# A change to a kernel

A Trainium2 kernel in raw Bass. Each change is traced through the code before it is run; then its result is given, and at the end why.

## The inputs

From the reference program:

~~~python
kernel_name = 'mk_conv_preact_d4_conv_nhwc128_46fb7a'
~~~

The reference program's inputs, by name, type and shape:

~~~text
x: float32 [16, 64, 64, 128]
L0_conv_w_qkv: float32 [128, 384]
L0_conv_w_out: float32 [128, 128]
L0_conv_b_out: float32 [128]
L0_conv_g_ln: float32 [128]
L0_conv_b_ln: float32 [128]
L1_conv_w1: float32 [128, 128, 16, 2]
L1_conv_w2: float32 [128, 128, 16, 2]
L1_conv_ff_w0: float32 [128, 512]
L1_conv_ff_b0: float32 [512]
L1_conv_ff_w1: float32 [512, 128]
L1_conv_ff_b1: float32 [128]
L1_conv_ln_g: float32 [128]
L1_conv_ln_b: float32 [128]
L2_conv_in_proj_w: float32 [512, 128]
L2_conv_conv_w: float32 [256, 1, 3, 3]
L2_conv_conv_b: float32 [256]
L2_conv_x_proj_w: float32 [4, 40, 256]
L2_conv_dt_proj_w: float32 [4, 256, 8]
L2_conv_dt_proj_b: float32 [4, 256]
L2_conv_A_logs: float32 [1024, 16]
L2_conv_Ds: float32 [1024]
L2_conv_norm_g: float32 [256]
L2_conv_norm_b: float32 [256]
L2_conv_out_proj_w: float32 [128, 256]
L3_conv_w1: float32 [4, 32, 32]
L3_conv_dw: float32 [3, 3, 1, 128]
L3_conv_in_proj_w: float32 [256, 128]
L3_conv_conv1d_w: float32 [128, 3]
L3_conv_conv1d_b: float32 [128]
L3_conv_x_proj_w: float32 [24, 128]
L3_conv_dt_proj_w: float32 [128, 8]
L3_conv_dt_proj_b: float32 [128]
L3_conv_A_log: float32 [128, 8]
L3_conv_D_param: float32 [128]
L3_conv_out_proj_w: float32 [128, 128]
L3_conv_gamma: float32 [128]
L3_conv_beta: float32 [128]
L3_conv_w2: float32 [4, 32, 32]
L3_conv_wout: float32 [4, 32, 32]
~~~

## The kernel

This version passes the check below. Parts that the changes do not touch are left out, as marked.

~~~python
import numpy as np
import concourse.bass as bass
from concourse import mybir
from contextlib import ExitStack
LAYERS = 4
P = 128
HW = 64
L = HW * HW
NT = 512
NCH = L // NT
ROWS = NT // HW
PW = HW + 2
MODES = 16
HEADS, DH = 4, 32
KDIR = 4
SN = 16
SN3 = 8
RANK = 8
GROUPS = 32
def shape_constants():
# ... lines 21 to 39 left out
    m1 = np.zeros((P, 1)); m1[32:96] = -1
    m2 = np.zeros((P, 1)); m2[64:96] = -1
    return np.concatenate([eye, cen, ones, grp, head, fw.reshape(P, 64), fh.reshape(P, 64),
                           fi.reshape(P, 256), onehot, m1, m2], 1).astype(f)
CONST_COLS = {}
# ... lines 45 to 50 left out
def program(nc, x_in, consts, d, out):
# ... lines 52 to 56 left out
    with ctx:
        def sb(name, cols, dt=fp32):
# ... lines 59 to 69 left out
        BIG1 = sb("BIG1", 2 * L + 8)
        BIG2 = sb("BIG2", 2 * L)
        WORK = sb("WORK", 15360)
        CST = sb("CST", NCONST)
# ... lines 74 to 76 left out
        XP2 = sb("XP2", KDIR * 2 * 104); DTW2 = sb("DTW2", KDIR * 2 * P)
        DTB2 = sb("DTB2", KDIR * 2); AN2 = sb("AN2", KDIR * 2 * SN)
        TAP3 = sb("TAP3", 9 * P); TAPU3 = sb("TAPU3", 3 * P)
        WZ3 = sb("WZ3", P); XP3 = sb("XP3", 104); DTW3 = sb("DTW3", P); DTB3 = sb("DTB3", 1)
        AN3 = sb("AN3", SN3); WO3 = sb("WO3", P); W23 = sb("W23", P); WOUT3 = sb("WOUT3", P)
        SEL = sb("SEL", 32 * P, bf16)
        VEC = sb("VEC", 40)
        SM = sb("SM", 32)
        GST = sb("GST", NCH * 6)
        HST2 = sb("HST2", 2 * SN); HST3 = sb("HST3", SN3)
# ... lines 87 to 89 left out
        vec = {n: VEC[:, i:i + 1] for i, n in enumerate(names)}
        vcol = {n: i for i, n in enumerate(names)}
        cst = {n: CST[:, a:b] for n, (a, b) in CONST_COLS.items()}
        EYE = cst["eye"]
        PS = ctx.enter_context(nc.psum_tensor("PS", [P, 8, NT], fp32))
        def bank(i):
            return PS[:, i, :]
        XNF = XN[:, 0:L]
# ... lines 98 to 103 left out
        def ch(j, w=NT):
            return slice(j * w, (j + 1) * w)
        KC = BIG1[:, 0:L]
        KT = BIG1[:, L:2 * L]
        VT = WORK[:, 0:L]
        QT = WORK[:, L:2 * L]
        QC = WORK[:, 2 * L:3 * L]
# ... lines 111 to 113 left out
        T0 = 3 * L
        SQ = [WORK[:, T0 + NT * i:T0 + NT * (i + 1)] for i in range(2)]
        RS = [WORK[:, T0 + NT * i:T0 + NT * (i + 1)] for i in (2, 3)]
        LV = WORK[:, T0 + 4 * NT:T0 + 5 * NT]
        SPEC = BIG2[:, :].rearrange("p (x y r o) -> p x y r o", x=2, y=MODES, r=2)
        HF = BIG1[:, 0:L]
        XT = [WORK[:, NT * i:NT * (i + 1)] for i in range(2)]
        S1 = [a.rearrange("p (y b m) -> p y b m", y=MODES, b=3)
              for a in (BIG1[:, L:L + 3 * 1024], WORK[:, 1024:4096])]
        FS = [WORK[:, L + 2048 * i:L + 2048 * (i + 1)] for i in range(2)]
        FT = [WORK[:, 2 * L + 2048 * i:2 * L + 2048 * (i + 1)] for i in range(2)]
# ... lines 125 to 133 stand in the diff
                    at_col[0] += n
                    return WORK[:, at_col[0] - n:at_col[0]]
                s.A = [XN[:, w * i:w * (i + 1)] for i in range(4)]
                order = [n % 5 for n in range(15)] + [5] if states == 16 else list(range(states))
# ... lines 138 to 151 stand in the diff
                s.dt_raw = sample_sem(tag + "_dt_raw")
                s.softplus = sample_sem(tag + "_softplus")
                s.dt_steps = sample_sem(tag + "_dt_steps")
                s.dt_made = sample_sem(tag + "_dt_made")
                s.du_ready = sample_sem(tag + "_du_ready")
                s.b_bcast = sample_sem(tag + "_b_bcast")
                s.b_copied = sample_sem(tag + "_b_copied")
                s.c_bcast = sample_sem(tag + "_c_bcast")
                s.decay = sample_sem(tag + "_decay")
                s.drive = sample_sem(tag + "_drive")
                s.scanned = sample_sem(tag + "_scanned")
                s.carried = sample_sem(tag + "_carried")
# ... lines 164 to 169 stand in the diff
                    return v.rearrange("p (d l) -> p d l", l=L)[:, :, bass.ds(pos * NT, NT)]
                return v.rearrange("p (d h w) -> p d w h", h=HW, w=HW)[:, :, bass.ds(pos * ROWS, ROWS), :]
            def like(s, ap, k):
                if k % 2 == 0:
                    return ap.rearrange("p (d l) -> p d l", l=NT)
                return ap.rearrange("p (d w h) -> p d w h", w=ROWS, h=HW)
            def position(s, k, c):
                return c if k < 2 else c * -1 + (NCH - 1)
            def chunks(s, e, body):
# ... lines 179 to 191 stand in the diff
                return
            e.wait_ge(s, v)
        BD1, WU3 = BIG1[:, 2 * P:3 * P], BIG1[:, 3 * P:4 * P]
        Z2 = BIG1[:, :2 * L].rearrange("p (d l) -> p d l", l=L)
        Y2 = BIG2[:, :].rearrange("p (d l) -> p d l", l=L)
        Q2 = [WORK[:, 1024 * i:1024 * (i + 1)].rearrange("p (d l) -> p d l", l=NT) for i in range(2)]
        R2 = [WORK[:, 2048 + NT * i:2048 + NT * (i + 1)] for i in range(2)]
        LV2 = WORK[:, 3072:3584]
# ... lines 200 to 205 stand in the diff
        act_setup = sem("act_setup"); pe_setup = sem("pe_setup"); vec_ready = sem("vec_ready")
        sample_done = sem("sample_done"); next_sample = sem("next_sample")
        x_loaded = sample_sem("x_loaded"); spec_loaded = sample_sem("spec_loaded"); x_stored = sample_sem("x_stored")
# ... lines 209 to 230 left out
        c3_done = sample_sem("c3_done"); c3_act = sample_sem("c3_act"); u3_proj = sample_sem("u3_proj")
        u3_act = sample_sem("u3_act"); g3_gated = sample_sem("g3_gated"); g3_fused = sample_sem("g3_fused")
        g3_out = sample_sem("g3_out"); pad3 = sample_sem("pad3"); z3_proj = sample_sem("z3_proj"); z3_act = sample_sem("z3_act")
        block = ctx.enter_context(nc.Block())
        w3 = lambda ap, **k: ap.rearrange("p (a b) -> p a b", **k)
        XP2v = XP2[:, :].rearrange("p (k d c) -> p k d c", k=KDIR, d=2)
        LOADS = [(CST[:, :], consts), (VEC[:, 0:len(names)], d["vecs"]), (WK[:, :], d["wk"]), (WQV[:, :], d["wqv"]),
                 (WO0[:, :], d["wo0"]), (FW0[:, :], d["ffw0"]), (w3(FW1[:, :], a=4), d["ffw1"]),
                 (BIG1[:, 0:2 * P], d["inpx"]), (WZ2[:, :], d["inpz"]),
                 (TAP2[:, :], d["cw2"].partition_broadcast(P)), (WO2[:, :], d["wo2"]),
                 (DTW2[96:96 + RANK, :], d["dtw2"]), (DTB2[:, :], d["dtb2"]), (AN2[:, :], d["al2"]),
                 (TAP3[:, :], d["dw3"].partition_broadcast(P)), (WU3, d["inpu3"]), (WZ3[:, :], d["inpz3"]),
                 (TAPU3[:, :], d["cw3"].partition_broadcast(P)), (DTW3[96:96 + RANK, :], d["dtw3"]),
                 (DTB3[:, :], d["dtb3"]), (AN3[:, :], d["al3"]), (WO3[:, :], d["wo3"]), (XP3[:, 96:104], d["xdt3"])]
# ... lines 245 to 248 left out
        BLOCKS += [(XP3[:, 32 * r:32 * r + 2 * SN3], d["xbc3"]) for r in range(3)]
        NLOADS = 16 * (len(LOADS) + len(BLOCKS))
        @block.sync
        def _(e):
# ... lines 253 to 258 left out
            with e.Fori(0, B) as b:
                e.dma_start(X[:, :], x_in[bass.ds(b, 1), :, :].rearrange("o p l -> (o p) l")).then_inc(x_loaded, 16)
                e.dma_start(BIG2[:, 0:L], d["spec1"]).then_inc(spec_loaded, 16)
                e.dma_start(BIG2[:, L:2 * L], d["spec2"]).then_inc(spec_loaded, 16)
# ... lines 263 to 272 left out
        @block.gpsimd
        def _(e):
# ... lines 275 to 293 stand in the diff
                            after(e, S.du_ready, 1, k, c, 1)
# ... lines 295 to 310 stand in the diff
                nc.gpsimd.memset(XN3[:, PW - 1, :], 0.0).then_inc(frame_zero, 1)
                edge = XN[:, PW - 1:PW - 1 + (PW - 1) * PW].rearrange("p (h w) -> p h w", w=PW)[:, :, 0:2]
                e.wait_ge(frame_zero, done + 2)
                nc.gpsimd.memset(edge, 0.0).then_inc(frame_zero, 1)
            with e.Fori(0, B) as b:
                if LAYERS > 2:
                    e.wait_ge(gn_stats, 3)
                    frame(0)
                    scan(S2)
                    e.wait_ge(S2.y_taken, KDIR * NCH)
# ... lines 321 to 324 left out
                        nc.gpsimd.tensor_tensor(Y2[:, :, ch(j)], Y2[:, :, ch(j)], Z2[:, :, ch(j)], MUL).then_inc(y_gated, 1)
                if LAYERS > 3:
# ... lines 327 to 332 stand in the diff
                        e.wait_ge(z3_act, NCH)
                        nc.gpsimd.tensor_tensor(Y3[:, ch(j)], Y3[:, ch(j)], Z3[:, ch(j)], MUL).then_inc(g3_gated, 1)
# ... lines 335 to 337 left out
        def _(e):
            def mm(o, w, r, start=True, stop=True):
                return nc.tensor.matmul(o, w, r, start=start, stop=stop)
            def group_norm(layer):
                e.wait_ge(gn_stats, layer + 1)
                mm(bank(7)[:, 0:1], cst["grp"], SM[:, 0:1]).then_inc(gn_mean, 1)
                e.wait_ge(gn_var, layer + 1)
                mm(bank(7)[:, 1:2], cst["grp"], SM[:, 4:5]).then_inc(gn_gvar, 1)
                e.wait_ge(xn_ready, 2 * layer + 2)
            def tail(layer, project):
                base = NCH * min(layer, 2)
                def variance(j):
# ... lines 350 to 352 left out
                    mm(bank(2 + j % 2), cst["ones"], SQ[j % 2]).then_inc(t_var, 1)
# ... lines 354 to 360 left out
            def block0():
                for j in range(NCH):
                    if j >= 2:
                        e.wait_ge(k_copied, j - 1)
                    mm(bank(j % 2), WK[:, :], XNF[:, ch(j)]).then_inc(k_proj, 1)
# ... lines 366 to 396 left out
                mm(bank(6)[:, P:2 * P], CT, WO0[:, :]).then_inc(m2_made, 1)
# ... lines 398 to 400 left out
            def block1():
# ... lines 402 to 427 left out
                for x in range(2):
                    for q in range(4):
# ... lines 430 to 434 left out
                        for i in range(4):
                            y = 4 * q + i
                            o = bank(4 + q % 2)[:, ch(i, P)]
                            mm(o, SPEC[:, x, y, 0, :], S1[x][:, y, 1:3, :].rearrange("p b m -> p (b m)"), True, False)
                            r = mm(o, SPEC[:, x, y, 1, :], S1[x][:, y, 0:2, :].rearrange("p b m -> p (b m)"), False, True)
# ... lines 440 to 449 left out
                for x in range(2):
                    for j in range(NCH):
# ... lines 452 to 455 left out
                        for i in range(2):
                            r = mm(bank(2 + j % 2)[:, 256 * i:256 * (i + 1)], FT[x][:, ch(2 * j + i, P)], cst["fi"])
                        r.then_inc(f_inv, 1)
                e.wait_ge(f_sum, 2 * NCH)
                def hidden(j):
                    for f in range(4):
                        if j:
                            e.wait_ge((h_reluA, h_reluV)[f // 2], 2 * (j - 1) + f % 2 + 1)
                        mm(bank(4 + f), FW0[:, ch(f, P)], HF[:, ch(j)]).then_inc(h_proj, 1)
                def project(j):
# ... lines 466 to 470 left out
                    e.wait_ge(h_reluV, 2 * j + 2)
                    for f in range(4):
# ... lines 473 to 484 stand in the diff
                        .then_inc(S.rows_ready, 1)
                def steps(k, c, h):
                    after(e, S.split_cast, 4, k, c, 2)
                    if h == 0:
                        after(e, S.softplus, 6 * w, k, c, 0)
                    else:
# ... lines 491 to 504 stand in the diff
                            if n + ahead < N:
                                f(k, c, par, n + ahead)
                            elif nxt:
                                f(*nxt, 1 - par, n + ahead - N)
                        after(e, S.weighed, N, k, c, n + 1)
                        if n == 0:
                            after(e, S.y_taken, 1, k, c, 0)
# ... lines 512 to 525 stand in the diff
                bcast_c(0, 0, 0, 1)
                bcast_b(0, 0, 0, 2)
                bcast_b(0, 0, 0, 3)
                bcast_b(0, 0, 0, 4)
                S.chunks(e, body)
            def block2():
                e.wait_ge(frame_zero, 3)
                for j in range(NCH):
                    for h in range(2):
# ... lines 535 to 537 left out
                        for t in range(9):
                            r = mm(bank(c % 4), TAP2[:, 256 * t + P * h:256 * t + P * (h + 1)], xn_tap(j, t), t == 0, t == 8)
                        r.then_inc(conv_done, 1)
                e.wait_ge(conv_act, 2 * NCH)
                scan(S2)
                e.wait_ge(S2.y_taken, KDIR * NCH)
                for j in range(NCH):
                    for h in range(2):
# ... lines 546 to 549 left out
                        mm(bank(4 + h), WZ2[:, ch(h, P)], xn_mid(j)).then_inc(z_proj, 1)
                def mean(j):
                    if j >= 2:
                        e.wait_ge(y_cent, j - 1)
                    mm(bank(j % 2), cst["ones"], Y2[:, 0, ch(j)], True, False)
                    mm(bank(j % 2), cst["ones"], Y2[:, 1, ch(j)], False, True).then_inc(y_mean, 1)
                def variance(j):
# ... lines 557 to 559 left out
                    mm(bank(2 + j % 2), cst["ones"], Q2[j % 2][:, 0, :], True, False)
                    mm(bank(2 + j % 2), cst["ones"], Q2[j % 2][:, 1, :], False, True).then_inc(y_var, 1)
                def project(j):
# ... lines 563 to 565 left out
                    mm(bank(6 + j % 2), WO2[:, 0:P], Y2[:, 0, ch(j)], True, False)
                    mm(bank(6 + j % 2), WO2[:, P:2 * P], Y2[:, 1, ch(j)], False, True).then_inc(y_out, 1)
# ... lines 568 to 571 left out
                    variance(j)
                    if j:
                        project(j - 1)
# ... lines 575 to 602 stand in the diff
                    e.wait_ge(g3_gated, j + 1)
                    return mm(bank(j % 2), WO3[:, :], Y3[:, ch(j)])
                e.wait_ge(S3.y_taken, NCH)
                tail(2, project)
                for j in range(NCH):
# ... lines 608 to 610 left out
                    mm(bank(4 + j % 2), WOUT3[:, :], Y3[:, ch(j)]).then_inc(g3_out, 1)
            e.wait_ge(weights_in, NLOADS)
            e.wait_ge(vec_setup, 1)
            mm(bank(7)[:, 0:1], cst["cen"], vec["b_out"])
            mm(bank(7)[:, 1:2], cst["cen"], vec["ffb1"]).then_inc(pe_setup, 1)
            e.wait_ge(vec_ready, 1)
            with e.Fori(0, B) as b:
                for layer, run in enumerate((block0, block1, block2, block3)[:LAYERS]):
# ... lines 619 to 622 left out
        def _(e):
            chain = [0]
            chain_sem = [act_setup]
            def act(o, i, f, **k):
                return nc.scalar.activation(o, i, f, **k)
# ... lines 628 to 631 left out
            def group_norm(layer):
                e.wait_ge(gn_gvar, layer + 1)
                link(act(SM[:, 6:7], bank(7)[:, 1:2], ACT.Ln, bias=vec["eps"]))
                act(SM[:, 7:8], SM[:, 6:7], ACT.Exp, scale=-0.5).then_inc(gn_rstd, 1)
            def tail(layer, bias):
                base = NCH * layer
                def rstd(j):
# ... lines 639 to 644 left out
                    act(RS[j % 2], LV, ACT.Exp, scale=-0.5).then_inc(t_rstd, 1)
                for j in range(NCH):
# ... lines 647 to 649 left out
                    act(SQ[j % 2], bank(j % 2), ACT.Square, bias=bias).then_inc(t_sq, 1)
# ... lines 651 to 653 left out
            def block0():
                for j in range(NCH):
                    e.wait_ge(k_proj, j + 1)
                    act(KC[:, ch(j)], bank(j % 2), ACT.Copy).then_inc(k_copied, 1)
                for g in range(2 * NCH):
                    e.wait_ge(q_shifted, g + 1)
                    act(w3(VT[:, ch(g, 256)], a=2), w3(bank(2 + g % 4), a=2)[:, :, P:2 * P], ACT.Copy).then_inc(v_copied, 1)
                e.wait_ge(k_shift, 1)
                e.wait_ge(k_copied, NCH)
                act(KC, KC, ACT.Exp, bias=KMX[:, 9:10], accum_out=KMX[:, 10:11]).then_inc(k_exp, 1)
                for i in range(4):
                    e.wait_ge(q_shifted, 4 * i + 4)
                    act(QT[:, ch(i, 1024)], QT[:, ch(i, 1024)], ACT.Exp).then_inc(q_exp, 1)
                for g in range(NCH):
                    e.wait_ge(qT_made, g + 1)
                    act(QC[:, ch(g)], bank(2 + g % 2), ACT.Copy).then_inc(qT_copied, 1)
                tail(0, vec["b_out_c"])
            def block1():
                def spectra(x, q):
# ... lines 673 to 680 left out
                    act(o, ps, ACT.Copy, scale=-1.0).then_inc(f_specn, 1)
# ... lines 682 to 684 left out
                for x in range(2):
                    for q in range(4):
# ... lines 687 to 689 left out
                        act(o, w3(bank(4 + q % 2), a=8), ACT.Copy).then_inc(f_mixc, 1)
                for x in range(2):
                    for q in range(4):
                        e.wait_ge(f_mixT, 4 * x + q + 1)
                        act(FT[x][:, ch(q)], bank(q % 2), ACT.Copy).then_inc(f_mixTc, 1)
                def relu(j):
                    for f in range(2):
# ... lines 697 to 699 left out
                        act(H1[j % 2][:, ch(f)], bank(4 + f), ACT.Relu, bias=vec[f"ffb0_{f}"]).then_inc(h_reluA, 1)
                base = NCH
                def square(j):
# ... lines 703 to 705 left out
                    act(SQ[j % 2], bank(j % 2), ACT.Square, bias=vec["ffb1_c"]).then_inc(t_sq, 1)
                def rstd(j):
# ... lines 708 to 710 left out
                    link(act(LV, bank(2 + j % 2), ACT.Ln, bias=vec["eps"]))
                    if j >= 2:
                        e.wait_ge(x_added, base + j - 1)
                    act(RS[j % 2], LV, ACT.Exp, scale=-0.5).then_inc(t_rstd, 1)
                relu(0)
                for j in range(NCH):
                    if j + 1 < NCH:
                        relu(j + 1)
                    square(j)
# ... lines 720 to 737 stand in the diff
                    if part == 0:
                        after(e, S.dt_raw, w, k, c, h + 1)
                        after(e, S.dt_steps, 2 * w, k, c, 2 * h)
                        act(S.TA, bank(7 - h), ACT.Abs, bias=bias).then_inc(S.softplus, 1)
                        own(1)
                        act(S.E, S.TA, ACT.Exp, scale=-1.0).then_inc(S.softplus, 1)
                    elif part == 1:
                        own(2)
                        act(S.TA, S.E, ACT.Square, bias=vec["series"], scale=3 ** -0.5).then_inc(S.softplus, 1)
                        act(S.MK, S.E, ACT.Relu, bias=vec["edge"], scale=-1.0).then_inc(S.softplus, 1)
# ... lines 748 to 756 stand in the diff
                    act(S.Bs[n % 4], bank(4 + n % 2), ACT.Copy).then_inc(S.b_copied, 1)
                def body(k, c, par, prv, nxt):
                    for n in range(N):
                        if n + 2 < N:
# ... lines 761 to 788 stand in the diff
            def exp_and_log():
                e.preload_act_table_set("natural_log_exp_and_others")
            def block2():
                for j in range(NCH):
                    for h in range(2):
                        c = 2 * j + h
                        e.wait_ge(conv_done, c + 1)
                        act(BIG1[:, h * L + j * NT:h * L + (j + 1) * NT], bank(c % 4), ACT.Silu,
                            bias=vec[f"cb{h}"]).then_inc(conv_act, 1)
                exp_and_log()
                e.wait_ge(conv_act, 2 * NCH)
                scan(S2)
                e.wait_ge(S2.du_ready, KDIR * NCH)
                for j in range(NCH):
                    for h in range(2):
                        e.wait_ge(z_proj, 2 * j + h + 1)
                        act(Z2[:, h, ch(j)], bank(4 + h), ACT.Silu).then_inc(z_act, 1)
                exp_and_log()
# ... lines 807 to 811 left out
                def rstd(j):
# ... lines 813 to 815 left out
                    link(act(LV2, bank(2 + j % 2), ACT.Ln, bias=vec["eps"], scale=0.5))
                    if j >= 2:
                        e.wait_ge(y_norm, j - 1)
                    act(R2[j % 2], LV2, ACT.Exp, scale=-0.5).then_inc(y_rstd, 1)
                square(0)
                for j in range(NCH):
                    if j + 1 < NCH:
# ... lines 823 to 841 stand in the diff
                    e.wait_ge(t_var, base + j + 1)
                    if base + j:
                        e.wait_ge(t_rstd, base + j)
                    link(act(LV, bank(2 + j % 2), ACT.Ln, bias=vec["eps"]))
                    if j >= 2:
                        e.wait_ge(g3_fused, j - 1)
                    act(RS[j % 2], LV, ACT.Exp, scale=-0.5).then_inc(t_rstd, 1)
# ... lines 849 to 856 left out
            exp_and_log()
            e.wait_ge(weights_in, NLOADS)
            for t in (AN2, AN3):
                link(act(t[:, :], t[:, :], ACT.Exp))
                link(act(t[:, :], t[:, :], ACT.Copy, scale=-1.0))
            with e.Fori(0, B) as b:
                chain[0], chain_sem[0] = 0, act_chain
                for layer, run in enumerate((block0, block1, block2, block3)[:LAYERS]):
# ... lines 865 to 869 left out
        def _(e):
# ... lines 871 to 901 left out
            def tail(layer, bias, g, b):
                for j in range(NCH):
                    e.wait_ge(t_rstd, NCH * layer + j + 1)
                    t = RS[j % 2]
                    V.scalar_tensor_tensor(t, bank(j % 2), bias, t, ADD, MUL).then_inc(t_norm, 1)
# ... lines 907 to 909 left out
            def block0():
# ... lines 911 to 934 left out
                V.tensor_tensor(CT, bank(6)[:, 0:P], cst["head"], MUL).then_inc(ctx_masked, 1)
# ... lines 936 to 940 left out
            def block1():
# ... lines 942 to 974 left out
                def relu(j):
                    for f in range(2, 4):
# ... lines 977 to 979 left out
                        V.tensor_scalar(H1[j % 2][:, ch(f)], bank(4 + f), vec[f"ffb0_{f}"], 0.0, ADD, MAX).then_inc(h_reluV, 1)
                relu(0)
                for j in range(NCH):
# ... lines 983 to 985 left out
                    t = RS[j % 2]
                    V.scalar_tensor_tensor(t, bank(j % 2), vec["ffb1_c"], t, ADD, MUL).then_inc(t_norm, 1)
# ... lines 988 to 999 stand in the diff
                    V.scalar_tensor_tensor(S.TA, S.TA, 13.0 / 16, S.E, ADD, MUL).then_inc(S.dt_steps, 1)
# ... lines 1001 to 1006 stand in the diff
                    y = S.cols(BIG2, S.y0, k, pos)
                    if k == 0:
                        u = S.cols(BIG1, S.u0, k, pos)
                        for h in range(w):
                            dd = vec[f"Dt{h}" if w == 2 else "Dp3"]
# ... lines 1012 to 1020 left out
                def states(k, c, n):
                    after(e, S.decay, N, k, c, n + 1)
                    after(e, S.drive, N, k, c, n + 1)
                    after(e, S.carried, N, k, c, n + 1 - N)
                    q = S.Bq[n]
                    for h in range(w):
                        a, b = S.A[n % 4][:, ch(h)], q[:, ch(h)]
# ... lines 1028 to 1030 left out
                        r = V.tensor_tensor_scan(b, a, b, 0.0 if first else S.HST[:, w * n + h:w * n + h + 1], MUL, ADD)
                    r.then_inc(S.scanned, 1)
                def body(k, c, par, prv, nxt):
                    rev = k >= 2
                    for n in range(N):
                        q = S.Bq[n]
                        after(e, S.scanned, N, k, c, n + 1)
                        last = 0 if rev else NT - 1
                        ends = q.rearrange("p (d l) -> p d l", l=NT)[:, :, last]
                        if isinstance(c, int) and c == NCH - 1:
                            V.memset(S.HST[:, w * n:w * n + w], 0.0).then_inc(S.carried, 1)
                        else:
                            V.tensor_copy(S.HST[:, w * n:w * n + w], ends).then_inc(S.carried, 1)
                        if n + 1 < N:
                            states(k, c, n + 1)
                        elif nxt:
                            states(*nxt, 0)
                        after(e, S.c_bcast, N, k, c, n + 1)
                        after(e, S.carried, N, k, c, n + 1)
                        qv = q.rearrange("p (d l) -> p d l", l=NT)
                        V.tensor_tensor(qv, qv, bank(2 + n % 2).unsqueeze(1).to_broadcast([P, w, NT]), MUL)\
# ... lines 1052 to 1067 stand in the diff
            def block2():
                scan(S2)
                normalise(2, xn_again)
                e.wait_ge(S2.y_taken, KDIR * NCH)
# ... lines 1072 to 1081 left out
                for j in range(NCH):
# ... lines 1083 to 1087 left out
                    link(V.tensor_tensor(y, y, R2[j % 2].unsqueeze(1).to_broadcast([P, 2, NT]), MUL))
                    for h in range(2):
                        r = V.tensor_scalar(Y2[:, h, ch(j)], Y2[:, h, ch(j)], vec[f"ng{h}"], vec[f"nb{h}"], MUL, ADD)
                    r.then_inc(y_norm, 1)
                    if j:
# ... lines 1093 to 1098 stand in the diff
                    t = RS[j % 2]
                    V.tensor_tensor(t, bank(j % 2), t, MUL).then_inc(t_norm, 1)
                    e.wait_ge(t_norm, 2 * NCH + j + 1)
                    link(V.tensor_scalar(t, t, vec["gam3"], vec["bet3"], MUL, ADD))
                    e.wait_ge(z3_act, 2 * NCH)
# ... lines 1104 to 1114 left out
            V.tensor_copy(w3(SEL[:, :], a=32), cst["onehot"].unsqueeze(2).to_broadcast([P, 32, P]))
            for h in range(2):
                link(V.tensor_tensor(vec[f"Dt{h}"], vec[f"D{h}"], vec[f"D{h + 2}"], ADD))
                link(V.tensor_tensor(vec[f"Dt{h}"], vec[f"Dt{h}"], vec[f"D{h + 4}"], ADD))
                link(V.tensor_tensor(vec[f"Dt{h}"], vec[f"Dt{h}"], vec[f"D{h + 6}"], ADD))
            for t, wt, n in ((TAP2, BIG1[:, 0:256], 9), (TAP3, BD1, 9), (TAPU3, WU3, 3)):
# ... lines 1121 to 1123 left out
            link(V.tensor_copy(vec["b_out_c"], bank(7)[:, 0:1]))
            V.tensor_copy(vec["ffb1_c"], bank(7)[:, 1:2]).then_inc(vec_ready, 1)
            e.wait_ge(vec_ready, 1)
            with e.Fori(0, B) as b:
                chain[0], chain_sem[0] = 0, dve_chain
                for layer, run in enumerate((block0, block1, block2, block3)[:LAYERS]):
# ... lines 1130 to 1133 left out
def kernel(**inputs):
# ... lines 1135 to 1139 left out
    col = lambda v: v.reshape(P, 1)
# ... lines 1141 to 1143 left out
    cols = [a["L0_conv_b_out"], fill(0), a["L0_conv_g_ln"], a["L0_conv_b_ln"], a["L1_conv_ff_b1"], fill(0),
# ... lines 1145 to 1148 left out
    xp = a["L2_conv_x_proj_w"].reshape(KDIR, RANK + 2 * SN, 2, P).transpose(3, 0, 2, 1)
    xp3 = a["L3_conv_x_proj_w"].T
    ip2, ip3 = a["L2_conv_in_proj_w"].T, a["L3_conv_in_proj_w"].T
    halves = lambda w: w.reshape(*w.shape[:-1], 2, P)
# ... lines 1153 to 1183 left out
~~~

## The check

Each version is built for the chip and then run in the instruction-level simulator with its race detector on. The run must end, and the outputs must be finite and agree with the reference within bounds. A version can fail by a data race, a semaphore race, a deadlock, NaN or inf, wrong values, a read of memory that it has not written, or a refusal by the build. The simulator fills memory that was never written with NaN and refuses most reads of bytes that still belong to an earlier tile.

## Change 1, to the kernel above

~~~diff
--- before.py
+++ after.py
@@ -125,9 +125,10 @@
         H1 = [WORK[:, 2048 * i:2048 * (i + 1)] for i in range(2)]
         TB = [sb(f"TB{i}", NT, bf16) for i in range(2)]
         class Scan:
-            def __init__(s, tag, halves, states, dirs, at, u0, y0, xp, dtw, dtb, an, hst, d0):
-                s.tag, s.halves, s.states, s.dirs = tag, halves, states, dirs
-                (s.p_xp, s.p_c1, s.p_r1, s.p_c2, s.p_r2, s.p_c3, s.p_dt, s.p_sp, s.p_cb, s.p_sum, s.p_du) = at
+            def __init__(s, tag, halves, states, dirs, at, u0, y0, xp, dtw, dtb, an, hst):
+                s.halves, s.states, s.dirs, s.ahead = halves, states, dirs, not at
+                if at:
+                    (s.p_xp, s.p_c1, s.p_r1, s.p_c2, s.p_r2, s.p_c3, s.p_dt, s.p_sp, s.p_cb, s.p_sum, s.p_du) = at
                 w = halves * NT
                 at_col = [0]
                 def take(n):
@@ -138,14 +139,15 @@
                 bufs = [take(w) for _ in range(max(order) + 1)]
                 s.Bq = [bufs[i] for i in order]
                 s.back = [next(m for m in range(1, states + 1) if order[n - m] == order[n]) for n in range(states)]
-                s.DT = [take(w) for _ in range(2)]
-                s.DU = [take(w) for _ in range(2)]
+                s.DT = take(L) if s.ahead else [take(w) for _ in range(2)]
+                s.DU = BIG2[:, y0:y0 + L] if s.ahead else [take(w) for _ in range(2)]
+                s.TB = take(L // 2).bitcast(bf16) if s.ahead else [t[:, :] for t in TB]
                 s.Bs = [take(NT) for _ in range(4)]
                 s.R = take(NT)
                 s.LE = take(w)
                 s.TA, s.E, s.MK = (take(NT) for _ in range(3))
                 s.u0, s.y0 = u0, y0
-                s.XP, s.DTW, s.DTB, s.AN, s.HST, s.D = xp, dtw, dtb, an, hst, d0
+                s.XP, s.DTW, s.DTB, s.AN, s.HST = xp, dtw, dtb, an, hst
                 s.rows_ready = sample_sem(tag + "_rows_ready")
                 s.split_cast = sample_sem(tag + "_split_cast")
                 s.split_rest = sample_sem(tag + "_split_rest")
@@ -164,6 +166,8 @@
                 s.weighed = sample_sem(tag + "_weighed")
                 s.summed = sample_sem(tag + "_summed")
                 s.y_taken = sample_sem(tag + "_y_taken")
+            def of(s, buf, c, par):
+                return buf[:, c * NT:(c + 1) * NT] if s.ahead else buf[par]
             def cols(s, big, start, k, pos):
                 v = big[:, start:start + s.halves * L]
                 if k % 2 == 0:
@@ -179,13 +183,17 @@
                 def pair(k, c, before, after):
                     body(k, c, 0, before, (k, c + 1))
                     body(k, c + 1, 1, (k, c), after)
+                if s.ahead:
+                    for c in range(0, NCH, 2):
+                        pair(0, c, (0, c - 1) if c else None, (0, c + 2) if c + 2 < NCH else None)
+                    return
                 for k in range(s.dirs):
                     pair(k, 0, (k - 1, NCH - 1) if k else None, (k, 2))
                     with e.Fori(1, NCH // 2 - 1) as i:
                         pair(k, 2 * i, (k, 2 * i - 1), (k, 2 * i + 2))
                     pair(k, NCH - 2, (k, NCH - 3), (k + 1, 0) if k + 1 < s.dirs else None)
-        S2 = Scan("s2", 2, SN, KDIR, (0, 5, 3, 7, 5, 9, 3, (7, 11), (8, 11), (11, 14), 15), 0, 0, XP2, DTW2, DTB2, AN2, HST2, None)
-        S3 = Scan("s3", 1, SN3, 1, (0, 3, 2, 4, 3, 5, 2, (4,), (5,), (7,), 7), L + 4, 0, XP3, DTW3, DTB3, AN3, HST3, None)
+        S2 = Scan("s2", 2, SN, KDIR, (0, 5, 3, 7, 5, 9, 3, (7, 11), (8, 11), (11, 14), 15), 0, 0, XP2, DTW2, DTB2, AN2, HST2)
+        S3 = Scan("s3", 1, SN3, 1, None, L + 4, 0, XP3, DTW3, DTB3, AN3, HST3)
         def after(e, s, per_chunk, k, c, off):
             v = c * per_chunk + (k * NCH * per_chunk + off)
             if isinstance(v, int) and v <= 0:
@@ -200,6 +208,7 @@
         X1 = BIG1[:, 0:L + 2]
         X2G = BIG1[:, 0:L]
         U3 = BIG1[:, L + 4:2 * L + 4]
+        GROUPS3 = [(0, 1, 2), (3, 4), (5, 6), (7,)]
         Y3 = BIG2[:, 0:L]
         Z3 = BIG2[:, L:2 * L]
         weights_in = sem("weights_in"); zeroed = sem("zeroed"); vec_setup = sem("vec_setup")
@@ -275,19 +284,24 @@
             for t in (BD1, W23, WOUT3):
                 nc.gpsimd.memset(t[:, :], 0.0).then_inc(zeroed, 1)
             nc.gpsimd.memset(XP3[:, 0:96], 0.0).then_inc(zeroed, 1)
-            def scan(S):
+            def steps_of(S):
                 w, N = S.halves, S.states
                 def sum_dt(k, c, par, h):
                     after(e, S.dt_steps, 2 * w, k, c, 2 * h + 2)
                     after(e, S.softplus, 6 * w, k, c, 6 * h + 6)
-                    dt = S.DT[par][:, ch(h)]
+                    dt = S.of(S.DT, c, par)[:, ch(h)]
                     nc.gpsimd.tensor_tensor(dt, dt, S.LE[:, ch(h)], ADD).then_inc(S.dt_made, 1)
                 def make_du(k, c, par):
                     after(e, S.dt_made, w, k, c, w)
-                    after(e, S.drive, N, k, c, -N)
+                    if not S.ahead:
+                        after(e, S.drive, N, k, c, -N)
                     pos = S.position(k, c)
-                    nc.gpsimd.tensor_tensor(S.like(S.DU[par], k), S.like(S.DT[par], k), S.cols(BIG1, S.u0, k, pos),
+                    nc.gpsimd.tensor_tensor(S.like(S.of(S.DU, c, par), k), S.like(S.of(S.DT, c, par), k), S.cols(BIG1, S.u0, k, pos),
                                             MUL).then_inc(S.du_ready, 1)
+                return sum_dt, make_du
+            def scan(S):
+                w, N = S.halves, S.states
+                sum_dt, make_du = steps_of(S)
                 def body(k, c, par, prv, nxt):
                     for n in range(N):
                         if n == 0:
@@ -295,16 +309,19 @@
                         after(e, S.b_copied, N, k, c, n + 1)
                         after(e, S.summed, N, k, c, n + 1 - S.back[n])
                         q = S.Bq[n].rearrange("p (d l) -> p d l", l=NT)
-                        u = S.DU[par].rearrange("p (d l) -> p d l", l=NT)
+                        u = S.of(S.DU, c, par).rearrange("p (d l) -> p d l", l=NT)
                         nc.gpsimd.tensor_tensor(q, u, S.Bs[n % 4].unsqueeze(1).to_broadcast([P, w, NT]),
                                                 MUL).then_inc(S.drive, 1)
-                        if nxt and n in S.p_sum:
+                        if S.ahead or not nxt:
+                            continue
+                        if n in S.p_sum:
                             sum_dt(*nxt, 1 - par, S.p_sum.index(n))
-                        if nxt and n == S.p_du:
+                        if n == S.p_du:
                             make_du(*nxt, 1 - par)
-                for h in range(w):
-                    sum_dt(0, 0, 0, h)
-                make_du(0, 0, 0)
+                if not S.ahead:
+                    for h in range(w):
+                        sum_dt(0, 0, 0, h)
+                    make_du(0, 0, 0)
                 S.chunks(e, body)
             def frame(done):
                 nc.gpsimd.memset(XN3[:, 0, :], 0.0).then_inc(frame_zero, 1)
@@ -327,6 +344,10 @@
                     e.wait_ge(y_gated, NCH)
                     e.wait_ge(y_out, NCH)
                     nc.gpsimd.memset(X1[:, 0:2], 0.0).then_inc(pad3, 1)
+                    sum_dt, make_du = steps_of(S3)
+                    for c in range(NCH):
+                        sum_dt(0, c, 0, 0)
+                        make_du(0, c, 0)
                     scan(S3)
                     for j in range(NCH):
                         e.wait_ge(S3.y_taken, j + 1)
@@ -473,12 +494,13 @@
                         r = mm(bank(j % 2), FW1[:, ch(f, P)], H1[j % 2][:, ch(f)], f == 0, f == 3)
                     return r
                 tail(1, project)
-            def scan(S):
+            def steps_of(S):
                 w, N = S.halves, S.states
                 def rows(k, c, h):
                     if h == 0:
                         after(e, S.split_rest, 2, k, c, 0)
-                        after(e, S.softplus, 6 * w, k, c, 0)
+                        if w == 2:
+                            after(e, S.softplus, 6 * w, k, c, 0)
                     src = S.cols(BIG1, S.u0, k, S.position(k, c))
                     wt = S.XP[:, 104 * (w * k + h):104 * (w * k + h + 1)]
                     mm(S.like(bank(6), k)[0:104, 0] if k % 2 else bank(6)[0:104, :], wt, src[:, h], h == 0, h == w - 1)\
@@ -491,14 +513,18 @@
                         after(e, S.split_rest, 2, k, c, 1)
                     mm(bank(7 - h), S.DTW[96:96 + RANK, P * (w * k + h):P * (w * k + h + 1)], S.R[96:96 + RANK, :])\
                         .then_inc(S.dt_raw, 1)
+                return rows, steps
+            def scan(S):
+                w, N = S.halves, S.states
+                rows, steps = steps_of(S)
                 def bcast_b(k, c, par, n):
                     after(e, S.split_cast, 4, k, c, 4)
                     after(e, S.b_copied, N, k, c, n - 1)
-                    mm(bank(4 + n % 2), SEL[0:96, ch(n, P)], TB[par][0:96, :]).then_inc(S.b_bcast, 1)
+                    mm(bank(4 + n % 2), SEL[0:96, ch(n, P)], S.of(S.TB, c, par)[0:96, :]).then_inc(S.b_bcast, 1)
                 def bcast_c(k, c, par, n):
                     after(e, S.split_cast, 4, k, c, 4)
                     after(e, S.weighed, N, k, c, n - 1)
-                    mm(bank(2 + n % 2), SEL[0:96, ch(N + n, P)], TB[par][0:96, :]).then_inc(S.c_bcast, 1)
+                    mm(bank(2 + n % 2), SEL[0:96, ch(N + n, P)], S.of(S.TB, c, par)[0:96, :]).then_inc(S.c_bcast, 1)
                 def body(k, c, par, prv, nxt):
                     for n in range(N):
                         for f, ahead in ((bcast_b, 5), (bcast_c, 2)):
@@ -512,14 +538,17 @@
                         for h in range(w):
                             r = mm(bank(h), EYE, S.Bq[n][:, ch(h)], n == 0, n == N - 1)
                         r.then_inc(S.summed, 1)
-                        if nxt and 0 <= n - S.p_xp < w:
+                        if S.ahead or not nxt:
+                            continue
+                        if 0 <= n - S.p_xp < w:
                             rows(*nxt, n - S.p_xp)
-                        if nxt and 0 <= n - S.p_dt < w:
+                        if 0 <= n - S.p_dt < w:
                             steps(*nxt, n - S.p_dt)
-                for h in range(w):
-                    rows(0, 0, h)
-                for h in range(w):
-                    steps(0, 0, h)
+                if not S.ahead:
+                    for h in range(w):
+                        rows(0, 0, h)
+                    for h in range(w):
+                        steps(0, 0, h)
                 bcast_b(0, 0, 0, 0)
                 bcast_b(0, 0, 0, 1)
                 bcast_c(0, 0, 0, 0)
@@ -575,28 +604,43 @@
                 project(NCH - 1)
             def block3():
                 e.wait_ge(frame_zero, 6)
-                for j in range(NCH):
-                    if j >= 2:
+                rows, steps = steps_of(S3)
+                def taps(j, some):
+                    if j >= 2 and some[0] == 0:
                         e.wait_ge(c3_act, j - 1)
-                    for t in range(9):
+                    for t in some:
                         r = mm(bank(j % 2), TAP3[:, ch(t, P)], xn_tap(j, t), t == 0, t == 8)
-                    r.then_inc(c3_done, 1)
+                    return r
                 e.wait_ge(pad3, 1)
-                for j in range(NCH):
-                    e.wait_ge(c3_act, j + 1)
-                    if j >= 2:
-                        e.wait_ge(u3_act, j - 1)
-                    for t in range(3):
-                        r = mm(bank(2 + j % 2), TAPU3[:, ch(t, P)], X1[:, NT * j + t:NT * j + t + NT], t == 0, t == 2)
-                    r.then_inc(u3_proj, 1)
-                for j in range(NCH):
-                    if j >= 2:
-                        e.wait_ge(z3_act, j - 1)
-                    mm(bank(4 + j % 2), WZ3[:, :], X1[:, NT * j + 2:NT * j + 2 + NT]).then_inc(z3_proj, 1)
+                todo = []
+                for group in GROUPS3:
+                    for j in group:
+                        taps(j, range(0, 5))
+                        if todo:
+                            todo.pop(0)()
+                        taps(j, range(5, 9)).then_inc(c3_done, 1)
+                        if todo:
+                            todo.pop(0)()
+                    while todo:
+                        todo.pop(0)()
+                    for j in group:
+                        e.wait_ge(c3_act, j + 1)
+                        if j >= 2:
+                            e.wait_ge(u3_act, j - 1)
+                        for t in range(3):
+                            r = mm(bank(2 + j % 2), TAPU3[:, ch(t, P)], X1[:, NT * j + t:NT * j + t + NT], t == 0, t == 2)
+                        r.then_inc(u3_proj, 1)
+                        if j >= 2:
+                            e.wait_ge(z3_act, j - 1)
+                        mm(bank(4 + j % 2), WZ3[:, :], X1[:, NT * j + 2:NT * j + 2 + NT]).then_inc(z3_proj, 1)
+                    for j in group:
+                        todo += [lambda j=j: (e.wait_ge(u3_act, j + 1), rows(0, j, 0)), lambda j=j: steps(0, j, 0)]
                 e.wait_ge(u3_act, NCH)
                 for j in range(NCH):
                     e.wait_ge(z3_act, NCH if j < 2 else NCH + j - 1)
                     mm(bank(4 + j % 2), W23[:, :], xn_mid(j)).then_inc(z3_proj, 1)
+                    if j in (1, 4):
+                        todo.pop(0)()
                 e.wait_ge(z3_act, 2 * NCH)
                 scan(S3)
                 def project(j):
@@ -720,18 +764,19 @@
                     if j:
                         rstd(j - 1)
                 rstd(NCH - 1)
-            def scan(S):
+            def steps_of(S):
                 w, N = S.halves, S.states
                 def split(k, c, par, part):
                     if part == 0:
                         after(e, S.rows_ready, w, k, c, w)
-                        after(e, S.b_bcast, N, k, c, -N)
-                        after(e, S.c_bcast, N, k, c, -N)
-                        act(TB[par][0:96, :], bank(6)[0:96, :], ACT.Copy).then_inc(S.split_cast, 1)
+                        if not S.ahead:
+                            after(e, S.b_bcast, N, k, c, -N)
+                            after(e, S.c_bcast, N, k, c, -N)
+                        act(S.of(S.TB, c, par)[0:96, :], bank(6)[0:96, :], ACT.Copy).then_inc(S.split_cast, 1)
                         act(S.R[96:96 + RANK, :], bank(6)[96:96 + RANK, :], ACT.Copy).then_inc(S.split_cast, 1)
                     else:
                         after(e, S.split_rest, 2, k, c, part)
-                        act(TB[par][0:96, :], S.R[0:96, :], ACT.Copy).then_inc(S.split_cast, 1)
+                        act(S.of(S.TB, c, par)[0:96, :], S.R[0:96, :], ACT.Copy).then_inc(S.split_cast, 1)
                 def softplus(k, c, par, h, part):
                     own = lambda i: after(e, S.softplus, 6 * w, k, c, 6 * h + i)
                     bias = S.DTB[:, w * k + h:w * k + h + 1]
@@ -748,9 +793,14 @@
                     else:
                         after(e, S.dt_made, w, k, c, 0)
                         act(S.LE[:, ch(h)], S.E, ACT.Ln, bias=vec["one"]).then_inc(S.softplus, 1)
-                        after(e, S.decay, N, k, c, -N)
-                        after(e, S.du_ready, 1, k, c, -1)
-                        act(S.DT[par][:, ch(h)], bank(7 - h), ACT.Relu, bias=bias).then_inc(S.softplus, 1)
+                        if not S.ahead:
+                            after(e, S.decay, N, k, c, -N)
+                            after(e, S.du_ready, 1, k, c, -1)
+                        act(S.of(S.DT, c, par)[:, ch(h)], bank(7 - h), ACT.Relu, bias=bias).then_inc(S.softplus, 1)
+                return split, softplus
+            def scan(S):
+                w, N = S.halves, S.states
+                split, softplus = steps_of(S)
                 def copy_b(k, c, n):
                     after(e, S.b_bcast, N, k, c, n + 1)
                     after(e, S.drive, N, k, c, n - 3)
@@ -761,28 +811,24 @@
                             copy_b(k, c, n + 2)
                         elif nxt:
                             copy_b(*nxt, n + 2 - N)
-                        if nxt and n == S.p_c1:
-                            split(*nxt, 1 - par, 0)
-                        if nxt and n == S.p_c2:
-                            split(*nxt, 1 - par, 1)
-                        if nxt and n == S.p_c3:
-                            split(*nxt, 1 - par, 2)
+                        if nxt and not S.ahead and n in (S.p_c1, S.p_c2, S.p_c3):
+                            split(*nxt, 1 - par, (S.p_c1, S.p_c2, S.p_c3).index(n))
                         if n == 0:
                             after(e, S.dt_made, w, k, c, w)
                         after(e, S.scanned, N, k, c, n - 3)
                         for h in range(w):
                             col = (w * k + h) * N + n
-                            r = act(S.A[n % 4][:, ch(h)], S.DT[par][:, ch(h)], ACT.Exp, scale=S.AN[:, col:col + 1])
+                            r = act(S.A[n % 4][:, ch(h)], S.of(S.DT, c, par)[:, ch(h)], ACT.Exp, scale=S.AN[:, col:col + 1])
                         r.then_inc(S.decay, 1)
-                        for h, start in enumerate(S.p_sp):
+                        for h, start in enumerate(() if S.ahead else S.p_sp):
                             if nxt and 0 <= n - start < 3:
                                 softplus(*nxt, 1 - par, h, n - start)
-                split(0, 0, 0, 0)
-                split(0, 0, 0, 1)
-                split(0, 0, 0, 2)
-                for h in range(w):
+                if not S.ahead:
                     for part in range(3):
-                        softplus(0, 0, 0, h, part)
+                        split(0, 0, 0, part)
+                    for h in range(w):
+                        for part in range(3):
+                            softplus(0, 0, 0, h, part)
                 copy_b(0, 0, 0)
                 copy_b(0, 0, 1)
                 S.chunks(e, body)
@@ -823,19 +869,31 @@
                         square(j + 1)
                     rstd(j)
             def block3():
-                for j in range(NCH):
-                    e.wait_ge(c3_done, j + 1)
-                    act(X1[:, 2 + j * NT:2 + (j + 1) * NT], bank(j % 2), ACT.Silu).then_inc(c3_act, 1)
-                for j in range(NCH):
-                    e.wait_ge(u3_proj, j + 1)
-                    act(U3[:, ch(j)], bank(2 + j % 2), ACT.Silu, bias=vec["cb3"]).then_inc(u3_act, 1)
-                for j in range(NCH):
-                    e.wait_ge(z3_proj, j + 1)
-                    act(Z3[:, ch(j)], bank(4 + j % 2), ACT.Silu).then_inc(z3_act, 1)
+                split, softplus = steps_of(S3)
+                def steps(j):
+                    for part in range(3):
+                        split(0, j, 0, part)
+                    for part in range(3):
+                        softplus(0, j, 0, 0, part)
+                for group in GROUPS3:
+                    for j in group:
+                        e.wait_ge(c3_done, j + 1)
+                        act(X1[:, 2 + j * NT:2 + (j + 1) * NT], bank(j % 2), ACT.Silu).then_inc(c3_act, 1)
+                    for j in group:
+                        e.wait_ge(u3_proj, j + 1)
+                        act(U3[:, ch(j)], bank(2 + j % 2), ACT.Silu, bias=vec["cb3"]).then_inc(u3_act, 1)
+                        e.wait_ge(z3_proj, j + 1)
+                        act(Z3[:, ch(j)], bank(4 + j % 2), ACT.Silu).then_inc(z3_act, 1)
+                    if group[-1] < NCH - 1:
+                        exp_and_log()
+                        for j in group:
+                            steps(j)
                 for j in range(NCH):
                     e.wait_ge(z3_proj, NCH + j + 1)
                     act(X2G[:, ch(j)], bank(4 + j % 2), ACT.Silu).then_inc(z3_act, 1)
                 exp_and_log()
+                for j in GROUPS3[-1]:
+                    steps(j)
                 scan(S3)
                 base = 2 * NCH
                 def rstd(j):
@@ -988,12 +1046,12 @@
                     e.wait_ge(t_norm, NCH + j + 1)
                     link(V.tensor_scalar(t, t, vec["g1"], vec["b1"], MUL, ADD))
                     V.tensor_tensor(X[:, ch(j)], X[:, ch(j)], t, ADD).then_inc(x_added, 1)
-            def scan(S):
+            def steps_of(S):
                 w, N = S.halves, S.states
                 def rest(k, c, par, part):
                     after(e, S.split_cast, 4, k, c, 3 if part else 1)
                     src = bank(6)[0:96, :] if part == 0 else S.R[0:96, :]
-                    V.scalar_tensor_tensor(S.R[0:96, :], TB[par][0:96, :], cst["m1" if part == 0 else "m2"][0:96, :],
+                    V.scalar_tensor_tensor(S.R[0:96, :], S.of(S.TB, c, par)[0:96, :], cst["m1" if part == 0 else "m2"][0:96, :],
                                            src, MUL, ADD).then_inc(S.split_rest, 1)
                 def log_small(k, c, h):
                     after(e, S.softplus, 6 * w, k, c, 6 * h + 5)
@@ -1001,6 +1059,10 @@
                     after(e, S.dt_steps, 2 * w, k, c, 2 * h + 1)
                     V.memset(SM[:, 12:13], 0.0)
                     V.copy_predicated(S.LE[:, ch(h)], S.MK.bitcast(mybir.dt.uint32), S.TA).then_inc(S.dt_steps, 1)
+                return rest, log_small
+            def scan(S):
+                w, N = S.halves, S.states
+                rest, log_small = steps_of(S)
                 def take_y(k, c):
                     after(e, S.summed, N, k, c, N)
                     pos = S.position(k, c)
@@ -1052,16 +1114,19 @@
                             .then_inc(S.weighed, 1)
                         if n == 0 and prv:
                             take_y(*prv)
-                        if nxt and n == S.p_r1:
+                        if S.ahead or not nxt:
+                            continue
+                        if n == S.p_r1:
                             rest(*nxt, 1 - par, 0)
-                        if nxt and n == S.p_r2:
+                        if n == S.p_r2:
                             rest(*nxt, 1 - par, 1)
-                        if nxt and n in S.p_cb:
+                        if n in S.p_cb:
                             log_small(*nxt, S.p_cb.index(n))
-                rest(0, 0, 0, 0)
-                rest(0, 0, 0, 1)
-                for h in range(w):
-                    log_small(0, 0, h)
+                if not S.ahead:
+                    rest(0, 0, 0, 0)
+                    rest(0, 0, 0, 1)
+                    for h in range(w):
+                        log_small(0, 0, h)
                 states(0, 0, 0)
                 S.chunks(e, body)
                 take_y(S.dirs - 1, NCH - 1)
@@ -1093,6 +1158,11 @@
                         add(j - 1)
                 add(NCH - 1)
             def block3():
+                rest, log_small = steps_of(S3)
+                for j in range(NCH):
+                    rest(0, j, 0, 0)
+                    rest(0, j, 0, 1)
+                    log_small(0, j, 0)
                 scan(S3)
                 for j in range(NCH):
                     e.wait_ge(t_rstd, 2 * NCH + j + 1)
~~~

### Trace

1. The hunks, in order.
   - `Scan.__init__`: `at=None` sets `s.ahead` for S3. Its `DT` becomes `take(L)`, `DU` becomes `BIG2[:, 0:L]`, and `TB` becomes `take(L // 2).bitcast(bf16)`.
   - `of` picks a chunk column or a parity buffer. `chunks` unrolls four pairs for S3.
   - `GROUPS3 = [(0,1,2),(3,4),(5,6),(7,)]`.
   - gpsimd: `sum_dt`/`make_du` for all eight chunks run before `scan(S3)`. The `drive` wait goes for S3.
   - PE: `rows`/`steps` (banks 6, 7) go through `todo`, between taps, u3, z3 and W23 matmuls. The `softplus` wait in `rows` is kept only for `w == 2`.
   - ACT: `split`/`softplus` run per group in block3. The `b_bcast`, `c_bcast`, `decay` and `du_ready` waits go for S3.
   - DVE: `rest`, `rest`, `log_small` per chunk run before `scan(S3)`.

2. Space in WORK for S3, with w = 512: Bq 8·512 = 4096, DT 4096, TB 2048, Bs 2048, R 512, LE 512, TA/E/MK 1536. The sum is 14848 of 15360 columns. S2 takes 6144+2048+2048+2048+512+1024+1536 = 15360, exactly full, and is unchanged by the hunk. The bitcast gives 4096 bf16 columns, so chunk 7 is 3584:4096, inside.

3. New overlap: S3's R, LE, TA, E and MK now occupy 12288:14848, which are SQ, RS and LV of the closing tail. Could the tail write them early? PE holds `e.wait_ge(S3.y_taken, NCH)` before `tail(2, project)`, and ACT's LV/RS writes wait for `t_var`. All per-chunk steps end before the last y is taken, so the reuse is ordered.

4. DU shares `BIG2[:, 0:L]` with Y2 half 0 and Y3. gpsimd waits `y_out` ≥ NCH before its first `make_du`, so Y2's matmul readers are finished. Y of chunk c replaces DU of chunk c in `take_y`, which waits `summed` 8c+8. Each sum follows a scan, and each scan follows its drive, so the last reader of DU chunk c is behind that wait.

5. `rows` for S3 loses its `softplus` wait. Bank 6 is read by the two ACT copies of split part 0 and by `rest` part 0. The remaining wait is `split_rest` ≥ 2c, and `rest` part 1 of chunk c−1 itself waits `split_cast` 4(c−1)+3, after both copies. Bank 7 keeps its guard: `steps` with h = 0 still waits `softplus` ≥ 6c. R[96:104] is rewritten by ACT after `rows_ready` c+1, and `rows` c is issued on PE after `steps` c−1. The Trainium skill's TensorE page states that matmuls start and complete in program order, so the read of R is over.

6. Other removed waits. TB, DT and DU now hold a column per chunk, so the parity-reuse waits on `b_bcast`, `decay` and `drive` guard nothing left within a sample. TA and MK keep `dt_steps` ≥ 2c; LE keeps `dt_made` ≥ c.

7. Progress in group 0 and group 1. PE runs taps 0, 1, 2 (tap 2 waits `c3_act` 1), then u3/z3 of 0, 1, 2. `todo` holds rows0, steps0, rows1, steps1, rows2, steps2. ACT does silus 0–2, u3/z3 of 0–2, then steps(0). PE: taps(3, 0–4) waits `c3_act` 2, rows0, taps(3, 5–8), then steps0 waits `split_cast` 2. ACT gives it from split(0) part 0. rows1 waits `split_rest` 2, given by DVE. steps1 waits `split_cast` 6 and `softplus` 6; ACT finishes softplus(0) on `dt_raw` 1, already issued. rows2 and steps2 drain next. This group advances.

8. Middle trip, group 2 = (5,6). taps(5) waits `c3_act` 4, reached in ACT's group 1 after steps(2), whose PE side was drained. rows3, steps3 (`split_cast` 14), rows4, steps4 (18) meet ACT's steps(3), steps(4), which precede silu(5). Group 3: taps(7) waits `c3_act` 6, then rows5, steps5, rows6, steps6 drain before `c3_act` 8 is needed. This also advances. At its end `todo` holds rows7 and steps7.

9. Last trip. ACT skips steps for group 3, since `if group[-1] < NCH - 1` is 7 < 7, false. `split_cast` then stands at 7·4 = 28. ACT enters the X2G loop: `e.wait_ge(z3_proj, NCH + j + 1)` for j = 0..7, and only after it come `exp_and_log()` and `for j in GROUPS3[-1]: steps(j)`. So split(7) needs `z3_proj` to reach 16 first.

10. PE in the W23 loop: j = 0 and j = 1 make `z3_proj` 9 and 10, and `if j in (1, 4): todo.pop(0)()` issues rows7. Its waits, `u3_act` 8 and `split_rest` 14, are met. j = 2, 3, 4 wait `z3_act` 9, 10, 11 and bring `z3_proj` to 13. At j = 4 the second pop runs steps7: `after(e, S.split_cast, 4, k, c, 2)` is 7·4+2 = 30. The count is 28.

11. Can anything else raise `split_cast`? Only `split` increments it, and split(7) sits on ACT behind the X2G loop. ACT completes j = 4 (`z3_proj` 13) and at j = 5 waits for 14. The matmul that makes 14 is PE's j = 5, behind steps7. PE waits for ACT and ACT for PE: a cycle on every schedule, in the first sample. DVE sits in `rest(0, 7, 0, 0)` waiting `split_cast` 29, and gpsimd in sum_dt(7) waiting `dt_steps` 16; neither breaks it.

12. Remaining place: gpsimd's `make_du` reads U3 with no `u3_act` wait of its own. It waits `dt_made`, whose sum waited `softplus` 6c+6, incremented by ACT after its u3 silu of that chunk on the strictly first-in-first-out ACT queue; that chunk's rows also waited `u3_act`. Ordered.

13. Weighing: the space, the overlaps and the removed waits close on printed lines. The cycle at PE's j = 4, `split_cast` 30 against ACT's `z3_proj` 14, is certain, and it comes before `scan(S3)` begins. The forecast is a deadlock, with no earlier fault found.

Verdict before the run: it deadlocks (chance of passing: 3 in 100).

### Result

The version deadlocked.

~~~text
DeadlockException: Deadlock detected!
simulate(): machine quiescent with 18 timeline(s) still parked — deadlock:
  core 0 I-109: parked on SemWait { wait: SyncWait { sync_type: semaphore, id: 180, ant_name: Some("x_added"), wait_mode: sem_ge_imm, wait_value: Some(32), wait_reg: None }, receive_overhead_ns: 0 }
  core 0 I-13223: parked on SemWait { wait: SyncWait { sync_type: semaphore, id: 216, ant_name: Some("z3_proj"), wait_mode: sem_ge_imm, wait_value: Some(14), wait_reg: None }, receive_overhead_ns: 8 }
  core 0 I-19351: parked on SemWait { wait: SyncWait { sync_type: semaphore, id: 119, ant_name: Some("s3_split_cast"), wait_mode: sem_ge_imm, wait_value: Some(29), wait_reg: None }, receive_overhead_ns: 7 }
[cut]
~~~

## Why change 1 failed

Another version passed the same check. Against the failing version:

~~~diff
--- before.py
+++ after.py
@@ -639,8 +639,9 @@
                 for j in range(NCH):
                     e.wait_ge(z3_act, NCH if j < 2 else NCH + j - 1)
                     mm(bank(4 + j % 2), W23[:, :], xn_mid(j)).then_inc(z3_proj, 1)
-                    if j in (1, 4):
+                    if j == 1:
                         todo.pop(0)()
+                todo.pop(0)()
                 e.wait_ge(z3_act, 2 * NCH)
                 scan(S3)
                 def project(j):
~~~

The PE queue and the ACT queue wait on each other in `block3`. In the W23 loop, `if j in (1, 4):` pops `steps(0, 7, 0)` straight after the j = 4 matmul, when `z3_proj` stands at 8 + 5 = 13. That `steps` begins with `after(e, S.split_cast, 4, k, c, 2)`, which is 7·4 + 2 = 30. The seven earlier chunks leave `split_cast` at 28.

Only chunk 7's `split` raises it further, and ACT runs it in `for j in GROUPS3[-1]:`, after the X2G loop. At j = 5 that loop waits `z3_proj` ≥ 8 + 5 + 1 = 14, which PE's next matmul would give. The message shows `z3_proj` parked at 14 (I-13223) and `s3_split_cast` at 29 (I-19351), the latter fitting DVE's `rest` for chunk 7. PE's own line is not among those printed.

The repair keeps the pop at j = 1 and moves the other `todo.pop(0)()` below the loop. All eight W23 matmuls then issue, `z3_proj` reaches 16, ACT leaves its loop and runs `steps(7)`. That breaks the cycle rather than hiding it.

The rule comes from the code: semaphore counts and per-engine issue order. The Trainium skill says engines synchronise only through semaphores and names unsatisfiable waits as a cause of hangs, so a chip would hang too (not run).

The trace in hindsight. The forecast was right, by the right cause. Steps 9 to 11 decided it: 28 against 30 on `split_cast`, 13 against 14 on `z3_proj`, both recounted, and the message prints the 14 and the DVE wait on 29.

Step 11's "gpsimd in sum_dt(7) waiting `dt_steps` 16" also recounts: 7·2 + 2. 

The passing version keeps the same overlaps and removed waits, so its pass bears out steps 2 to 6 and 12 in the simulator only. Steps 7 and 8 are borne out by the failing run itself: the wait on 14 is reached only after all four groups advanced. No deciding line was left out.

To carry over. When work queued on one engine is slotted into another loop, compare each wait of the slotted piece with where the signalling engine's own program order puts that signal, above all for the last group, whose place differs from the others.
